# A change to a kernel

A Trainium2 kernel in Tile for eight cores. Each change is traced through the code before it is run; then its result is given, and at the end why.

## The inputs

From the reference program:

~~~python
kernel_name = 'mk_xattn_seq_d1_seqx_r8_237627'
_drawn_inputs = setup_float32
def setup_float32(seed: int=0):
    np.random.seed(seed)
    _w = jnp.asarray
    def _rec_inputs():
        import jax
        import jax.numpy as jnp
        _rk = jax.random.key(0)
        x = -0.0002928 + 1 * jax.random.normal(jax.random.fold_in(_rk, 1), (64, 64, 256), jnp.float32)
        _lenS = 64 - jax.random.randint(jax.random.fold_in(_rk, 7), (64,), 0, max(1, 64 // 4) + 1, jnp.int32)
        _lenS2 = 64 - jax.random.randint(jax.random.fold_in(_rk, 8), (64,), 0, max(1, 64 // 4) + 1, jnp.int32)
        _ctx_2048P = jax.random.normal(jax.random.fold_in(_rk, 11), (64, 16, 256), jnp.float32)
        _ctx_2048c = jax.random.dirichlet(jax.random.fold_in(_rk, 511), 0.3 * jnp.ones((16,), jnp.float32), (64, 64))
        _ctx_2048t = jnp.einsum('bsk,bkd->bsd', _ctx_2048c, _ctx_2048P)
        _ctx_2048t = _ctx_2048t * jax.lax.rsqrt(jnp.mean(jnp.square(_ctx_2048t)) + 1e-12) * 0.953939
        ctx_2048 = -1.39393e-06 + 0.999914 * (_ctx_2048t + 0.3 * jax.random.normal(jax.random.fold_in(_rk, 611), (64, 64, 256), jnp.float32))
        return (x, ctx_2048)
    x, ctx_2048 = _rec_inputs()
    def _L0_xattn_setup():
        import jax, jax.numpy as jnp
        import numpy as np
        N, C, S, S2, H, CTX = (4, 64, 256, 256, 8, 64)
        EPS = 1e-05
        key = jax.random.key(0)
        ks = jax.random.split(key, 6)
        sd = lambda fan: 1.0 / np.sqrt(fan)
        return {'input': jax.random.normal(ks[0], (N, C, S), jnp.float32), 'context': jax.random.normal(ks[1], (N, CTX, S2), jnp.float32), 'gamma': jnp.ones((C,), jnp.float32), 'beta': jnp.zeros((C,), jnp.float32), 'Wq': jax.random.normal(ks[2], (C * H, C), jnp.float32) * sd(C), 'bq': jnp.zeros((C * H,), jnp.float32), 'Wkv': jax.random.normal(ks[3], (C * H * 2, CTX), jnp.float32) * sd(CTX), 'bkv': jnp.zeros((C * H * 2,), jnp.float32), 'Wo': jax.random.normal(ks[4], (C, C * H), jnp.float32) * sd(C * H), 'bo': jnp.zeros((C,), jnp.float32)}
    _L0_xattn_all = _L0_xattn_setup()
    _L0_xattn_in = {k: v for k, v in _L0_xattn_all.items() if k in ('gamma', 'beta', 'Wq', 'bq', 'Wkv', 'bkv', 'Wo', 'bo')}
    del _L0_xattn_all
    return {'x': x, 'ctx_2048': ctx_2048, 'L0_xattn_gamma': _L0_xattn_in['gamma'], 'L0_xattn_beta': _L0_xattn_in['beta'], 'L0_xattn_Wq': _L0_xattn_in['Wq'], 'L0_xattn_bq': _L0_xattn_in['bq'], 'L0_xattn_Wkv': _L0_xattn_in['Wkv'], 'L0_xattn_bkv': _L0_xattn_in['bkv'], 'L0_xattn_Wo': _L0_xattn_in['Wo'], 'L0_xattn_bo': _L0_xattn_in['bo']}
def setup_float32(seed=0):
    import zlib
    import numpy as np
    out = dict(_drawn_inputs(seed))
    spreads = {'L0_xattn_gamma': (1.0, 0.2),
     'L0_xattn_beta': (0.0, 0.1),
     'L0_xattn_bq': (0.0, 0.1),
     'L0_xattn_bkv': (0.0, 0.1),
     'L0_xattn_bo': (0.0, 0.1)}
    factors = {}
    for name, (base, spread) in spreads.items():
        noise = np.random.default_rng([zlib.crc32(name.encode()), seed]).standard_normal(out[name].shape)
        drawn = base * np.exp(spread * noise) if base else spread * noise
        out[name] = jnp.asarray(drawn.astype(out[name].dtype))
    for name, factor in factors.items():
        out[name] = (out[name] * factor).astype(out[name].dtype)
    return out
def setup_inputs():
    return {k: jnp.asarray(v).astype(jnp.bfloat16) for k, v in setup_float32(0).items()}
~~~

## The kernel

This version passes the check below.

~~~python
from contextlib import ExitStack
from concourse import bass, mybir
BF16 = mybir.dt.bfloat16
F32 = mybir.dt.float32
ALU = mybir.AluOpType
ACTF = mybir.ActivationFunctionType
ENG = mybir.EngineType
CORES = ("core_a", "core_b", "hbm")
def input_shard_spec():
    return {"x": (CORES, None, None), "ctx_2048": (CORES, None, None)}
def col2(v):
    a = v[:]
    return bass.AP(tensor=a.tensor, offset=a.offset, ap=[[0, 2], [1, 64], [1, 1]])
def kernel(tc, ins, outs):
    nc = tc.nc
    x, ctx = ins["x"], ins["ctx_2048"]
    gamma, beta = ins["L0_xattn_gamma"], ins["L0_xattn_beta"]
    wq, bq = ins["L0_xattn_Wq"], ins["L0_xattn_bq"]
    wkv, bkv = ins["L0_xattn_Wkv"], ins["L0_xattn_bkv"]
    wo, bo = ins["L0_xattn_Wo"], ins["L0_xattn_bo"]
    out = outs[0]
    with ExitStack() as es:
        const = es.enter_context(tc.sbuf_pool(name="const", bufs=1))
        work = es.enter_context(tc.sbuf_pool(name="work", bufs=3))
        ps_s = es.enter_context(tc.psum_pool(name="ps_s", bufs=2))
        ps_z = es.enter_context(tc.psum_pool(name="ps_z", bufs=1))
        ps_b = es.enter_context(tc.psum_pool(name="ps_b", bufs=1))
        es.enter_context(tc.manual_schedule(engines={ENG.PE, ENG.DVE, ENG.Activation, ENG.SP, ENG.Pool}))
        x_sb = const.tile([128, 4, 256], BF16, name="x_sb")
        nc.sync.dma_start(out=x_sb[:, 0, :], in_=x[0:2].rearrange("t c s -> (t c) s"))
        nc.sync.dma_start(out=x_sb[:, 1:4, :], in_=x[2:8].rearrange("(j t) c s -> (t c) j s", t=2))
        wq_sb = const.tile([128, 4, 64], BF16, name="wq_sb")
        nc.sync.dma_start(out=wq_sb[:], in_=wq[:, :].rearrange("(h p) c -> p h c", p=128))
        wk_sb = const.tile([128, 4, 64], BF16, name="wk_sb")
        nc.sync.dma_start(out=wk_sb[:], in_=wkv[0:512, :].rearrange("(h p) c -> p h c", p=128))
        gb_sb = const.tile([128, 2], BF16, name="gb_sb")
        nc.sync.dma_start(out=gb_sb[:, 0:1], in_=col2(gamma))
        ctxd = const.tile([128, 8, 256], BF16, name="ctxd")
        for dup in range(2):
            nc.sync.dma_start(out=ctxd[64 * dup : 64 * dup + 64, 0:2], in_=ctx[0:2].rearrange("b d s -> d b s"))
        for dup in range(2):
            nc.sync.dma_start(out=ctxd[64 * dup : 64 * dup + 64, 2:8], in_=ctx[2:8].rearrange("b d s -> d b s"))
        wv_sb = const.tile([128, 4, 64], BF16, name="wv_sb")
        nc.sync.dma_start(out=wv_sb[:], in_=wkv[512:1024, :].rearrange("(h p) c -> p h c", p=128))
        wo_sb = const.tile([64, 512], BF16, name="wo_sb")
        nc.sync.dma_start(out=wo_sb[:], in_=wo[:, :])
        bq_sb = const.tile([128, 4], BF16, name="bq_sb")
        beta_sb = const.tile([128, 64], BF16, name="beta_sb")
        nc.gpsimd.dma_start(out=beta_sb[:], in_=bass.AP(tensor=beta[:].tensor, offset=beta[:].offset, ap=[[0, 128], [1, 64]]))
        nc.gpsimd.dma_start(out=bq_sb[:], in_=bq[:].rearrange("(h p) -> p h", p=128))
        bv_sb = const.tile([128, 4], BF16, name="bv_sb")
        nc.sync.dma_start(out=bv_sb[:], in_=bkv[512:1024].rearrange("(h p) -> p h", p=128))
        nc.sync.dma_start(out=gb_sb[:, 1:2], in_=col2(bo))
        one = const.tile([128, 1], F32, name="one")
        nc.vector.memset(one[:, 0:1], 1.0)
        half = const.tile([128, 3], F32, name="half")
        nc.gpsimd.memset(half[:], -0.5)
        junk = const.tile([128, 256], BF16, name="junk")
        nc.scalar.activation(out=junk[:, 0:1], in_=one[:, 0:1], func=ACTF.Exp)
        warm = const.tile([128, 512], BF16, name="warm")
        nc.vector.memset(warm[:], 1.0)
        blk = const.tile([128, 3, 128], F32, name="blk")
        nc.vector.memset(blk[:], 0.0)
        nc.vector.memset(blk[0:64, 0, :], 1.0 / 16384)
        nc.vector.memset(blk[64:128, 1, :], 1.0 / 16384)
        nc.vector.memset(blk[0:64, 2, 0:64], 1.0 / 16384)
        nc.vector.memset(blk[64:128, 2, 64:128], 1.0 / 16384)
        a_sb = [const.tile([128, 2, 2, 128], BF16, name=f"a_sb{hq}") for hq in range(2)]
        nc.gpsimd.memset(a_sb[0][:], 0.0)
        nc.gpsimd.memset(a_sb[1][:], 0.0)
        ident = const.tile([128, 128], BF16, name="ident")
        nc.gpsimd.memset(ident[:], 1.0)
        nc.gpsimd.affine_select(
            out=ident[:], in_=ident[:], pattern=[[-1, 128]], compare_op=ALU.is_equal,
            fill=0.0, base=0, channel_multiplier=1,
        )
        ctxT = const.tile([128, 8, 2, 65], BF16, name="ctxT")
        nc.gpsimd.memset(ctxT[:, :, :, 64:65], 1.0)
        w_ps = ps_s.tile([128, 2, 512], F32, name="s_ps")
        small = w_ps[:, 1, 0:32]
        a_ps = ps_z.tile([128, 2, 512], F32, name="z_ps")
        pair = ps_b.tile([128, 2, 512], F32, name="pair")
        bank = [pair[:, i, :] for i in range(2)]
        def spin(n, w=512):
            for _ in range(n):
                nc.tensor.matmul(bank[1][:, 0:w], lhsT=warm[:, 0:128], rhs=warm[:, 0:w], start=True, stop=True)
        st = const.tile([128, 4, 2], F32, name="st")
        sm = const.tile([128, 5, 2], F32, name="sm")
        m2 = const.tile([128, 5], F32, name="m2")
        nv = const.tile([128, 5], F32, name="nv")
        rs = const.tile([128, 5], F32, name="rs")
        nm = const.tile([128, 5], F32, name="nm")
        gbf = const.tile([128, 2], F32, name="gbf")
        qb_t = const.tile([128, 4, 64], F32, name="qb_t")
        qb_f = const.tile([128, 4], F32, name="qb_f")
        qb_b = const.tile([128, 4], BF16, name="qb_b")
        gs = [[const.tile([128, 2, 2, 256], BF16, name=f"g{j}_{hq}") for hq in range(2)] for j in range(4)]
        nb = const.tile([128, 2, 4], F32, name="nb")
        us = const.tile([128, 8], F32, name="us")
        xn = const.tile([128, 4, 256], BF16, name="xn")
        junk2 = const.tile([128, 256], BF16, name="junk2")
        def square(j):
            nc.scalar.activation(out=junk[:], in_=x_sb[:, j, :], func=ACTF.Square, accum_out=st[:, j, 1:2])
        def total(j):
            nc.vector.tensor_scalar(
                out=junk2[:], in0=x_sb[:, j, :], scalar1=1.0, scalar2=0.0, op0=ALU.mult, op1=ALU.add, accum_out=st[:, j, 0:1],
            )
        def fold(hp):
            for par in range(2):
                r = slice(64 * par, 64 * par + 64)
                for t in range(2):
                    nc.tensor.matmul(
                        a_ps[64 * t : 64 * t + 64, par, 64 * hp : 64 * hp + 64],
                        lhsT=wq_sb[r, hp, :], rhs=wk_sb[r, hp, :], start=True, stop=True,
                    )
        def fold_out(hq, t, eng):
            r = slice(64 * t, 64 * t + 64)
            dst = a_sb[hq][r, t].rearrange("p h (a d) -> p a h d", a=2)
            src = a_ps[r, :, 128 * hq : 128 * hq + 128].rearrange("p a (h d) -> p a h d", h=2)
            if eng is nc.scalar:
                nc.scalar.activation(out=dst, in_=src, func=ACTF.Identity, scale=gbf[r, 0:1])
            else:
                nc.vector.tensor_scalar(out=dst, in0=src, scalar1=gbf[r, 0:1], scalar2=None, op0=ALU.mult)
        def colsum(hq):
            for hi in range(2):
                c = 16 + 2 * hq + hi
                nc.tensor.matmul(small[:, c : c + 1], lhsT=a_sb[hq][:, 0, hi, :], rhs=warm[:, 0:1], start=True, stop=True)
        def first(t, hq, bk):
            for hi in range(2):
                nc.tensor.matmul(bank[bk][:, 256 * hi : 256 * hi + 256], lhsT=a_sb[hq][:, t, hi, :], rhs=x_sb[:, 0, :], start=True, stop=True)
        def first_out(t, hq, bk):
            nc.vector.scalar_tensor_tensor(
                out=gs[0][hq][:, t], in0=bank[bk].rearrange("p (h q) -> p h q", h=2), scalar=rs[:, t : t + 1],
                in1=nb[:, t, 2 * hq : 2 * hq + 2].unsqueeze(2).to_broadcast([128, 2, 256]), op0=ALU.mult, op1=ALU.add,
            )
        def moments(c):
            nc.vector.tensor_copy(out=sm[:, c, :], in_=small[:, 2 * c.start : 2 * c.stop].rearrange("p (i k) -> p i k", k=2))
            yield
            nc.vector.tensor_tensor(out=m2[:, c], in0=sm[:, c, 0], in1=sm[:, c, 0], op=ALU.mult)
            yield
            nc.vector.tensor_tensor(out=nv[:, c], in0=sm[:, c, 1], in1=m2[:, c], op=ALU.subtract)
            yield
            nc.vector.tensor_scalar(out=nv[:, c], in0=nv[:, c], scalar1=0.0, scalar2=1e-5, op0=ALU.max, op1=ALU.add)
            nc.gpsimd.tensor_tensor(out=rs[:, c], in0=nv[:, c], in1=half[:, 0 : c.stop - c.start], op=ALU.pow)
            yield
        def moments(c):
            nc.vector.tensor_copy(out=sm[:, c, :], in_=small[:, 2 * c.start : 2 * c.stop].rearrange("p (i k) -> p i k", k=2))
            yield
            nc.vector.tensor_tensor(out=m2[:, c], in0=sm[:, c, 0], in1=sm[:, c, 0], op=ALU.mult)
            yield
            nc.vector.tensor_tensor(out=nv[:, c], in0=sm[:, c, 1], in1=m2[:, c], op=ALU.subtract)
            yield
            nc.vector.tensor_scalar(out=nv[:, c], in0=nv[:, c], scalar1=0.0, scalar2=1e-5, op0=ALU.max, op1=ALU.add)
            nc.gpsimd.tensor_tensor(out=rs[:, c], in0=nv[:, c], in1=half[:, 0 : c.stop - c.start], op=ALU.pow)
            yield
        def context(b0, b1, c_ps):
            n = 2 * (b1 - b0)
            c_ps = c_ps[:, 0 : 64 * n].rearrange("p (i d) -> p i d", d=64)
            for i in range(n):
                b, kt = b0 + i // 2, i % 2
                nc.tensor.transpose(c_ps[:, i, :], ctxd[64:128, b, 128 * kt : 128 * kt + 128], ident[64:128, 64:128])
            nc.vector.tensor_copy(out=ctxT[:, b0:b1, :, 0:64], in_=c_ps.rearrange("p (b k) d -> p b k d", k=2))
        spin(5)
        for j in range(4):
            square(j)
        total(0)
        nc.gpsimd.tensor_tensor(out=qb_t[:], in0=wq_sb[:], in1=beta_sb[:].unsqueeze(1).to_broadcast([128, 4, 64]), op=ALU.mult)
        total(1)
        for t in range(2):
            nc.tensor.matmul(small[:, 2 * t : 2 * t + 2], lhsT=blk[:, t, :], rhs=st[:, 0, :], start=True, stop=True)
        spin(1)
        for hp in range(4):
            fold(hp)
        total(2)
        m = moments(slice(0, 2))
        next(m)
        total(3)
        next(m)
        nc.vector.tensor_reduce(out=qb_f[:], in_=qb_t[:], op=ALU.add, axis=mybir.AxisListType.X)
        next(m)
        nc.vector.tensor_tensor(out=qb_b[:], in0=qb_f[:], in1=bq_sb[:], op=ALU.add)
        nc.vector.tensor_copy(out=gbf[:, 0:1], in_=gb_sb[:, 0:1])
        next(m)
        fold_out(0, 0, nc.scalar)
        fold_out(1, 0, nc.scalar)
        fold_out(0, 1, nc.scalar)
        fold_out(1, 1, nc.scalar)
        nc.tensor.matmul(small[:, 4:10], lhsT=blk[:, 2, :], rhs=st[:, 1:4, :].rearrange("p a b -> p (a b)"), start=True, stop=True)
        for hp in range(4):
            for par in range(2):
                r = slice(64 * par, 64 * par + 64)
                nc.tensor.matmul(small[r, 12 + hp : 13 + hp], lhsT=wk_sb[r, hp, :], rhs=qb_b[r, hp : hp + 1], start=True, stop=True)
        colsum(0)
        first(0, 0, 0)
        m = moments(slice(2, 5))
        next(m)
        nc.vector.tensor_copy(out=us[:, 0:6], in_=small[:, 12:18])
        next(m)
        nc.vector.scalar_tensor_tensor(out=nm[:, 0:2], in0=sm[:, 0:2, 0], scalar=-1.0, in1=rs[:, 0:2], op0=ALU.mult, op1=ALU.mult)
        next(m)
        for t in range(2):
            nc.vector.scalar_tensor_tensor(
                out=nb[:, t, 0:2], in0=us[:, 4:6], scalar=nm[:, t : t + 1], in1=us[:, 0:2], op0=ALU.mult, op1=ALU.add,
            )
        next(m)
        first_out(0, 0, 0)
        colsum(1)
        first(0, 1, 1)
        c_ps = ps_z.tile([128, 2, 512], F32, name="z_ps")
        context(0, 2, c_ps[:, 0, :].bitcast(BF16))
        nc.vector.tensor_copy(out=us[:, 6:8], in_=small[:, 18:20])
        for t in range(2):
            nc.vector.scalar_tensor_tensor(
                out=nb[:, t, 2:4], in0=us[:, 6:8], scalar=nm[:, t : t + 1], in1=us[:, 2:4], op0=ALU.mult, op1=ALU.add,
            )
        first_out(0, 1, 1)
        nc.gpsimd.tensor_tensor(out=nm[:, 2:5], in0=sm[:, 2:5, 0], in1=rs[:, 2:5], op=ALU.mult)
        for j in range(1, 4):
            nc.gpsimd.tensor_scalar(
                out=xn[:, j, :], in0=x_sb[:, j, :], scalar1=rs[:, j + 1 : j + 2], scalar2=nm[:, j + 1 : j + 2],
                op0=ALU.mult, op1=ALU.subtract,
            )
        woT = const.tile([128, 4, 64], BF16, name="woT")
        bt_sb = const.tile([128, 4, 64], BF16, name="bt_sb")
        ob = const.tile([128, 1], F32, name="ob")
        turned = pair[:, 1, 256:512].bitcast(BF16)
        def out_weights():
            w = turned[:, 0:256].rearrange("p (h c) -> p h c", c=64)
            for hp in range(4):
                nc.tensor.transpose(w[:, hp, :], wo_sb[:, 128 * hp : 128 * hp + 128], ident[0:64, 0:64])
            nc.vector.tensor_copy(out=woT[:], in_=w)
        def out_fold():
            f = pair[:, 0, 256:512].rearrange("p (h c) -> p h c", c=64)
            for hp in range(4):
                for par in range(2):
                    r = slice(64 * par, 64 * par + 64)
                    nc.tensor.matmul(f[r, hp, :], lhsT=wv_sb[r, hp, :], rhs=woT[r, hp, :], start=True, stop=True)
            nc.vector.tensor_copy(out=bt_sb[:], in_=f)
            o = pair[:, 0, 256:257]
            for hp in range(4):
                for t in range(2):
                    nc.tensor.matmul(o[64 * t : 64 * t + 64, :], lhsT=woT[:, hp, :], rhs=bv_sb[:, hp : hp + 1], start=hp == 0, stop=hp == 3)
            nc.vector.tensor_copy(out=gbf[:, 1:2], in_=gb_sb[:, 1:2])
            nc.vector.tensor_tensor(out=ob[:], in0=o, in1=gbf[:, 1:2], op=ALU.add)
        res = [const.tile([128, 256], BF16, name=f"res{j}") for j in range(4)]
        every = [const.tile([128, 8, 256], BF16, name=f"every{j}") for j in range(4)]
        zt = [const.tile([128, 4, 256], BF16, name=f"zt{b}") for b in range(8)]
        p_t, z_t, zn_t = {}, {}, {}
        def scores(n):
            u, kt = n // 2, n % 2
            b, hq = u // 2, u % 2
            s_ps = ps_s.tile([128, 2, 512], F32, name="s_ps")
            for par in range(2):
                r = slice(64 * par, 64 * par + 64)
                nc.tensor.matmul(
                    s_ps[:, par, :], lhsT=ctxd[r, b, 128 * kt : 128 * kt + 128],
                    rhs=gs[b // 2][hq][r, b % 2].rearrange("p h q -> p (h q)"), start=True, stop=True,
                )
            p = p_t[n] = work.tile([128, 2, 2, 256], BF16, name="p", bufs=5)
            nc.scalar.activation(
                out=p[:].rearrange("p a h q -> p (a h q)"), in_=s_ps[:].rearrange("p a c -> p (a c)"), func=ACTF.Exp, scale=0.125,
            )
        z_ps, rc_t = {}, {}
        def values(u):
            b = u // 2
            z = z_ps[u] = ps_z.tile([128, 2, 512], F32, name="z_ps")
            for qt in range(2):
                for hi in range(2):
                    for par in range(2):
                        for kt in range(2):
                            c = 65 * (2 * hi + par)
                            nc.tensor.matmul(
                                z[:, qt, c : c + 65], lhsT=p_t[2 * u + kt][:, par, hi, 128 * qt : 128 * qt + 128],
                                rhs=ctxT[:, b, kt, :], start=kt == 0, stop=kt == 1,
                            )
            rc = rc_t[u] = work.tile([128, 2, 4], F32, name="rc")
            nc.vector.reciprocal(out=rc[:], in_=z[:, :, 0:260].rearrange("p t (h d) -> p t h d", d=65)[:, :, :, 64])
        def scale(u):
            zv = z_ps[u][:, :, 0:260].rearrange("p t (h d) -> p t h d", d=65)
            zn = zn_t[u] = work.tile([128, 2, 4, 64], BF16, name="zn")
            nc.vector.tensor_tensor(out=zn[:], in0=zv[:, :, :, 0:64], in1=rc_t[u][:].unsqueeze(3).to_broadcast([128, 2, 4, 64]), op=ALU.mult)
        def turn(u):
            b, hq = u // 2, u % 2
            t_ps = turned.rearrange("p (h q) -> p h q", h=2)
            for qt in range(2):
                for hi in range(2):
                    nc.tensor.transpose(
                        t_ps[:, hi, 128 * qt : 128 * qt + 128],
                        zn_t[u][:, qt, 2 * hi : 2 * hi + 2, :].rearrange("p a d -> p (a d)"), ident[:],
                    )
            nc.vector.tensor_copy(out=zt[b][:, 2 * hq : 2 * hq + 2, :], in_=t_ps)
        def project(j, hp):
            for t in range(2):
                r = slice(64 * t, 64 * t + 64)
                nc.tensor.matmul(bank[t][:, 0:256], lhsT=a_sb[hp // 2][r, t, hp % 2, :], rhs=xn[r, j, :], start=True, stop=True)
        def project_out(j, hp):
            nc.vector.tensor_scalar(out=gs[j][hp // 2][:, :, hp % 2, :], in0=pair[:, :, 0:256], scalar1=us[:, hp : hp + 1], scalar2=None, op0=ALU.add)
        o_v = out[:, :, :].rearrange("(r j t) c s -> j t c r s", r=8, t=2)
        def finish(j, ts=(0, 1)):
            f_ps = pair[:, 0, 256:512]
            for hp in range(4):
                for t in ts:
                    nc.tensor.matmul(f_ps[64 * t : 64 * t + 64, :], lhsT=bt_sb[:, hp, :], rhs=zt[2 * j + t][:, hp, :], start=hp == 0, stop=hp == 3)
            r = slice(64 * ts[0], 64 * ts[-1] + 64)
            nc.vector.scalar_tensor_tensor(out=res[j][r], in0=f_ps[r], scalar=ob[r], in1=x_sb[r, j, :], op0=ALU.add, op1=ALU.add)
        def send(j):
            inc = cc.remote_dma_broadcast_einops(every[j][:], res[j][:], remote_sem=cc.sems[j], repeat="R p f -> S p R f")
            cc.wait_inc(cc.sems[j], inc, acquire=[every[j][:]])
            nc.sync.dma_start(out=o_v[j, 0], in_=every[j][0:64])
            nc.sync.dma_start(out=o_v[j, 1], in_=every[j][64:128])
        with tc.collective(replica_groups=[list(range(8))], shared_outs=[e[:] for e in every], sems=4) as cc:
            scores(0)
            scores(1)
            first(1, 0, 0)
            first_out(1, 0, 0)
            first(1, 1, 1)
            first_out(1, 1, 1)
            scores(2)
            project(1, 0)
            project_out(1, 0)
            for u in range(16):
                if 2 * u + 3 < 32:
                    scores(2 * u + 3)
                values(u)
                scale(u)
                if u >= 1:
                    turn(u - 1)
                if u < 11:
                    project((u + 1) // 4 + 1, (u + 1) % 4)
                    project_out((u + 1) // 4 + 1, (u + 1) % 4)
                if u == 11:
                    out_weights()
                if u == 12:
                    out_fold()
                if u in (12, 13, 14):
                    finish(u - 12)
                    send(u - 12)
                if 2 * u + 4 < 32:
                    scores(2 * u + 4)
                if u == 1:
                    context(2, 4, turned)
                if u == 2:
                    context(4, 8, turned)
            turn(15)
            finish(3)
            send(3)
~~~

## The check

Each version is built for the chip and then run in the instruction-level simulator with its race detector on. The run must end, and the outputs must be finite and agree with the reference within bounds. A version can fail by a data race, a semaphore race, a deadlock, NaN or inf, wrong values, a read of memory that it has not written, or a refusal by the build. The simulator fills memory that was never written with NaN and refuses most reads of bytes that still belong to an earlier tile. Tile gives a tile its slot at its first write; tiles of one tag take their slots in the order in which the code first writes them, while other ready work may be reordered; a deadlock over slots is found when the kernel is built. The race detector takes semaphore waits and drains, with what follows from them, as order. Queue order serves between TensorE's matmuls and transposes, except in the row-tile case below; on another engine it does not order a compute instruction's write after an earlier compute instruction's read, whatever the distance. It also counts as data races, when nothing orders them, two engines on one PSUM bank and 32-partition quadrant, reads included; two matmuls from different row tiles of one tiling mode into one bank and quadrant; and two Pool instructions in which different Q7 cores both read or both write the same 16 partitions, the cores being counted from each operand's start partition. A wait on an engine's compute instruction covers its earlier compute instructions. Most reads of SBUF or PSUM bytes last written under another tensor's name are refused, padding included.

## Change 1, to the kernel above

~~~diff
--- before.py
+++ after.py
@@ -24,17 +24,16 @@
         work = es.enter_context(tc.sbuf_pool(name="work", bufs=3))
         ps_s = es.enter_context(tc.psum_pool(name="ps_s", bufs=2))
         ps_z = es.enter_context(tc.psum_pool(name="ps_z", bufs=1))
-        ps_b = es.enter_context(tc.psum_pool(name="ps_b", bufs=1))
         es.enter_context(tc.manual_schedule(engines={ENG.PE, ENG.DVE, ENG.Activation, ENG.SP, ENG.Pool}))
         x_sb = const.tile([128, 4, 256], BF16, name="x_sb")
         nc.sync.dma_start(out=x_sb[:, 0, :], in_=x[0:2].rearrange("t c s -> (t c) s"))
-        nc.sync.dma_start(out=x_sb[:, 1:4, :], in_=x[2:8].rearrange("(j t) c s -> (t c) j s", t=2))
         wq_sb = const.tile([128, 4, 64], BF16, name="wq_sb")
         nc.sync.dma_start(out=wq_sb[:], in_=wq[:, :].rearrange("(h p) c -> p h c", p=128))
         wk_sb = const.tile([128, 4, 64], BF16, name="wk_sb")
         nc.sync.dma_start(out=wk_sb[:], in_=wkv[0:512, :].rearrange("(h p) c -> p h c", p=128))
         gb_sb = const.tile([128, 2], BF16, name="gb_sb")
         nc.sync.dma_start(out=gb_sb[:, 0:1], in_=col2(gamma))
+        nc.sync.dma_start(out=x_sb[:, 1:4, :], in_=x[2:8].rearrange("(j t) c s -> (t c) j s", t=2))
         ctxd = const.tile([128, 8, 256], BF16, name="ctxd")
         for dup in range(2):
             nc.sync.dma_start(out=ctxd[64 * dup : 64 * dup + 64, 0:2], in_=ctx[0:2].rearrange("b d s -> d b s"))
@@ -78,9 +77,10 @@
         nc.gpsimd.memset(ctxT[:, :, :, 64:65], 1.0)
         w_ps = ps_s.tile([128, 2, 512], F32, name="s_ps")
         small = w_ps[:, 1, 0:32]
-        a_ps = ps_z.tile([128, 2, 512], F32, name="z_ps")
-        pair = ps_b.tile([128, 2, 512], F32, name="pair")
-        bank = [pair[:, i, :] for i in range(2)]
+        early = ExitStack()
+        ps_e = early.enter_context(tc.psum_pool(name="ps_e", bufs=1))
+        bank = [ps_e.tile([128, 512], F32, name=f"bank{i}") for i in range(2)]
+        a_ps = [ps_z.tile([128, 2, 512], F32, name="z_ps"), ps_s.tile([128, 2, 512], F32, name="s_ps")]
         def spin(n, w=512):
             for _ in range(n):
                 nc.tensor.matmul(bank[1][:, 0:w], lhsT=warm[:, 0:128], rhs=warm[:, 0:w], start=True, stop=True)
@@ -110,13 +110,13 @@
                 r = slice(64 * par, 64 * par + 64)
                 for t in range(2):
                     nc.tensor.matmul(
-                        a_ps[64 * t : 64 * t + 64, par, 64 * hp : 64 * hp + 64],
+                        a_ps[hp // 2][64 * t : 64 * t + 64, par, 64 * (hp % 2) : 64 * (hp % 2) + 64],
                         lhsT=wq_sb[r, hp, :], rhs=wk_sb[r, hp, :], start=True, stop=True,
                     )
         def fold_out(hq, t, eng):
             r = slice(64 * t, 64 * t + 64)
             dst = a_sb[hq][r, t].rearrange("p h (a d) -> p a h d", a=2)
-            src = a_ps[r, :, 128 * hq : 128 * hq + 128].rearrange("p a (h d) -> p a h d", h=2)
+            src = a_ps[hq][r, :, 0:128].rearrange("p a (h d) -> p a h d", h=2)
             if eng is nc.scalar:
                 nc.scalar.activation(out=dst, in_=src, func=ACTF.Identity, scale=gbf[r, 0:1])
             else:
@@ -125,12 +125,12 @@
             for hi in range(2):
                 c = 16 + 2 * hq + hi
                 nc.tensor.matmul(small[:, c : c + 1], lhsT=a_sb[hq][:, 0, hi, :], rhs=warm[:, 0:1], start=True, stop=True)
-        def first(t, hq, bk):
+        def first(t, hq, dst):
             for hi in range(2):
-                nc.tensor.matmul(bank[bk][:, 256 * hi : 256 * hi + 256], lhsT=a_sb[hq][:, t, hi, :], rhs=x_sb[:, 0, :], start=True, stop=True)
-        def first_out(t, hq, bk):
+                nc.tensor.matmul(dst[:, 256 * hi : 256 * hi + 256], lhsT=a_sb[hq][:, t, hi, :], rhs=x_sb[:, 0, :], start=True, stop=True)
+        def first_out(t, hq, src):
             nc.vector.scalar_tensor_tensor(
-                out=gs[0][hq][:, t], in0=bank[bk].rearrange("p (h q) -> p h q", h=2), scalar=rs[:, t : t + 1],
+                out=gs[0][hq][:, t], in0=src.rearrange("p (h q) -> p h q", h=2), scalar=rs[:, t : t + 1],
                 in1=nb[:, t, 2 * hq : 2 * hq + 2].unsqueeze(2).to_broadcast([128, 2, 256]), op0=ALU.mult, op1=ALU.add,
             )
         def moments(c):
@@ -161,59 +161,58 @@
                 nc.tensor.transpose(c_ps[:, i, :], ctxd[64:128, b, 128 * kt : 128 * kt + 128], ident[64:128, 64:128])
             nc.vector.tensor_copy(out=ctxT[:, b0:b1, :, 0:64], in_=c_ps.rearrange("p (b k) d -> p b k d", k=2))
         spin(5)
-        for j in range(4):
-            square(j)
+        square(0)
         total(0)
         nc.gpsimd.tensor_tensor(out=qb_t[:], in0=wq_sb[:], in1=beta_sb[:].unsqueeze(1).to_broadcast([128, 4, 64]), op=ALU.mult)
-        total(1)
         for t in range(2):
             nc.tensor.matmul(small[:, 2 * t : 2 * t + 2], lhsT=blk[:, t, :], rhs=st[:, 0, :], start=True, stop=True)
-        spin(1)
+        m = moments(slice(0, 2))
+        next(m)
         for hp in range(4):
             fold(hp)
+        nc.vector.tensor_copy(out=gbf[:, 0:1], in_=gb_sb[:, 0:1])
+        next(m)
+        nc.vector.tensor_reduce(out=qb_f[:], in_=qb_t[:], op=ALU.add, axis=mybir.AxisListType.X)
+        next(m)
+        total(1)
+        next(m)
+        nc.vector.tensor_tensor(out=qb_b[:], in0=qb_f[:], in1=bq_sb[:], op=ALU.add)
         total(2)
-        m = moments(slice(0, 2))
-        next(m)
         total(3)
-        next(m)
-        nc.vector.tensor_reduce(out=qb_f[:], in_=qb_t[:], op=ALU.add, axis=mybir.AxisListType.X)
-        next(m)
-        nc.vector.tensor_tensor(out=qb_b[:], in0=qb_f[:], in1=bq_sb[:], op=ALU.add)
-        nc.vector.tensor_copy(out=gbf[:, 0:1], in_=gb_sb[:, 0:1])
-        next(m)
         fold_out(0, 0, nc.scalar)
+        square(1)
         fold_out(1, 0, nc.scalar)
+        square(2)
+        square(3)
         fold_out(0, 1, nc.scalar)
         fold_out(1, 1, nc.scalar)
-        nc.tensor.matmul(small[:, 4:10], lhsT=blk[:, 2, :], rhs=st[:, 1:4, :].rearrange("p a b -> p (a b)"), start=True, stop=True)
         for hp in range(4):
             for par in range(2):
                 r = slice(64 * par, 64 * par + 64)
                 nc.tensor.matmul(small[r, 12 + hp : 13 + hp], lhsT=wk_sb[r, hp, :], rhs=qb_b[r, hp : hp + 1], start=True, stop=True)
         colsum(0)
-        first(0, 0, 0)
-        m = moments(slice(2, 5))
-        next(m)
+        first(0, 0, bank[0])
+        nc.vector.scalar_tensor_tensor(out=nm[:, 0:2], in0=sm[:, 0:2, 0], scalar=-1.0, in1=rs[:, 0:2], op0=ALU.mult, op1=ALU.mult)
         nc.vector.tensor_copy(out=us[:, 0:6], in_=small[:, 12:18])
-        next(m)
-        nc.vector.scalar_tensor_tensor(out=nm[:, 0:2], in0=sm[:, 0:2, 0], scalar=-1.0, in1=rs[:, 0:2], op0=ALU.mult, op1=ALU.mult)
-        next(m)
         for t in range(2):
             nc.vector.scalar_tensor_tensor(
                 out=nb[:, t, 0:2], in0=us[:, 4:6], scalar=nm[:, t : t + 1], in1=us[:, 0:2], op0=ALU.mult, op1=ALU.add,
             )
-        next(m)
-        first_out(0, 0, 0)
+        first_out(0, 0, bank[0])
         colsum(1)
-        first(0, 1, 1)
-        c_ps = ps_z.tile([128, 2, 512], F32, name="z_ps")
-        context(0, 2, c_ps[:, 0, :].bitcast(BF16))
+        first(0, 1, bank[1])
+        nc.tensor.matmul(small[:, 4:10], lhsT=blk[:, 2, :], rhs=st[:, 1:4, :].rearrange("p a b -> p (a b)"), start=True, stop=True)
+        m = moments(slice(2, 5))
         nc.vector.tensor_copy(out=us[:, 6:8], in_=small[:, 18:20])
+        next(m)
         for t in range(2):
             nc.vector.scalar_tensor_tensor(
                 out=nb[:, t, 2:4], in0=us[:, 6:8], scalar=nm[:, t : t + 1], in1=us[:, 2:4], op0=ALU.mult, op1=ALU.add,
             )
-        first_out(0, 1, 1)
+        next(m)
+        first_out(0, 1, bank[1])
+        next(m)
+        next(m)
         nc.gpsimd.tensor_tensor(out=nm[:, 2:5], in0=sm[:, 2:5, 0], in1=rs[:, 2:5], op=ALU.mult)
         for j in range(1, 4):
             nc.gpsimd.tensor_scalar(
@@ -223,9 +222,8 @@
         woT = const.tile([128, 4, 64], BF16, name="woT")
         bt_sb = const.tile([128, 4, 64], BF16, name="bt_sb")
         ob = const.tile([128, 1], F32, name="ob")
-        turned = pair[:, 1, 256:512].bitcast(BF16)
         def out_weights():
-            w = turned[:, 0:256].rearrange("p (h c) -> p h c", c=64)
+            w = pair[:, 1, 256:512].bitcast(BF16)[:, 0:256].rearrange("p (h c) -> p h c", c=64)
             for hp in range(4):
                 nc.tensor.transpose(w[:, hp, :], wo_sb[:, 128 * hp : 128 * hp + 128], ident[0:64, 0:64])
             nc.vector.tensor_copy(out=woT[:], in_=w)
@@ -281,7 +279,7 @@
             nc.vector.tensor_tensor(out=zn[:], in0=zv[:, :, :, 0:64], in1=rc_t[u][:].unsqueeze(3).to_broadcast([128, 2, 4, 64]), op=ALU.mult)
         def turn(u):
             b, hq = u // 2, u % 2
-            t_ps = turned.rearrange("p (h q) -> p h q", h=2)
+            t_ps = pair[:, 1, 256:512].bitcast(BF16).rearrange("p (h q) -> p h q", h=2)
             for qt in range(2):
                 for hi in range(2):
                     nc.tensor.transpose(
@@ -292,7 +290,7 @@
         def project(j, hp):
             for t in range(2):
                 r = slice(64 * t, 64 * t + 64)
-                nc.tensor.matmul(bank[t][:, 0:256], lhsT=a_sb[hp // 2][r, t, hp % 2, :], rhs=xn[r, j, :], start=True, stop=True)
+                nc.tensor.matmul(pair[:, t, 0:256], lhsT=a_sb[hp // 2][r, t, hp % 2, :], rhs=xn[r, j, :], start=True, stop=True)
         def project_out(j, hp):
             nc.vector.tensor_scalar(out=gs[j][hp // 2][:, :, hp % 2, :], in0=pair[:, :, 0:256], scalar1=us[:, hp : hp + 1], scalar2=None, op0=ALU.add)
         o_v = out[:, :, :].rearrange("(r j t) c s -> j t c r s", r=8, t=2)
@@ -311,11 +309,17 @@
         with tc.collective(replica_groups=[list(range(8))], shared_outs=[e[:] for e in every], sems=4) as cc:
             scores(0)
             scores(1)
-            first(1, 0, 0)
-            first_out(1, 0, 0)
-            first(1, 1, 1)
-            first_out(1, 1, 1)
+            g_ps = ps_z.tile([128, 2, 512], F32, name="z_ps")
+            first(1, 0, g_ps[:, 0, :])
+            first(1, 1, g_ps[:, 1, :])
+            context(0, 2, bank[0].bitcast(BF16))
             scores(2)
+            first_out(1, 0, g_ps[:, 0, :])
+            first_out(1, 1, g_ps[:, 1, :])
+            early.close()
+            ps_b = es.enter_context(tc.psum_pool(name="ps_b", bufs=1))
+            pair = ps_b.tile([128, 2, 512], F32, name="pair")
+            turned = pair[:, 1, 256:512].bitcast(BF16)
             project(1, 0)
             project_out(1, 0)
             for u in range(16):
~~~

### Trace

1. The diff, hunk by hunk.
- Pools: `ps_b` leaves the top; the `x_sb[:, 1:4, :]` load moves behind the `gb_sb[:, 0:1]` load on SP.
- PSUM: `pair` is no longer opened early. New pool `ps_e` holds `bank0` and `bank1` (one 2 KiB bank each). `a_ps` becomes two tiles, one of tag `z_ps` and one of tag `s_ps`.
- `fold`, `fold_out`: indexed by `hp // 2` and `hp % 2`.
- `first`, `first_out`: take a destination or source in place of a bank number.
- Preamble: squares, totals, moments, folds and the `small[:, 4:10]` matmul are reordered; `spin(1)` and the old `c_ps` tile go.
- `out_weights`, `turn`, `project`: name `pair` directly.
- Collective entry: `g_ps` of tag `z_ps`, `context(0, 2, bank[0]...)`, then `early.close()` and a new `ps_b` with `pair` and `turned`.

2. PSUM space. `ps_s` is 2 slots of 4 KiB, or 4 banks; `ps_z` is 2 banks; `ps_e` is 2 banks. That is 8 banks, all that the Trainium skill's PSUM page gives. `ps_b` needs 2 and is opened after `early.close()`. Among the PSUM pools `ps_e` was opened last, so closing it frees the top and `ps_b` fits there.

3. Are slots of `s_ps` in a cycle? First writes in code order: `w_ps` by the two `blk` matmuls into `small`, then `a_ps[1]` by `fold(2)`, then scores 0, 1, 2. `w_ps` and `a_ps[1]` fill both slots. `a_ps[1]` is last read by `fold_out(1, 1, nc.scalar)`, and `w_ps` by the second moments copy and the copy `us[:, 6:8]`. All of these precede `scores(0)` in the code, and none needs a score. `scores(2)` needs the slot of score 0, freed by the Exp on ACT. No cycle.

4. Slots of `z_ps` (one slot): `a_ps[0]` is first written in `fold(0)` and last read in `fold_out(1, 0)`; `g_ps` is written by `first(1, 0, ...)` and last read by `first_out(1, 1, ...)`; then comes `values(0)`. PE issues first(1,0), first(1,1), the transposes and score 2, and DVE issues the context copy and both `first_out`. Each wait points to earlier code. It closes.

5. `fold` by hand. hp=0: `a_ps[0][.., par, 0:64]`; hp=1: `a_ps[0][.., par, 64:128]`; hp=2: `a_ps[1][.., par, 0:64]`; hp=3: `a_ps[1][.., par, 64:128]`. `fold_out(hq, t)` reads `a_ps[hq][r, :, 0:128]` as (a, h, d) with h=2, d=64, so h is `hp % 2` of group hq, and the destination is viewed `p a h d` from (h, (a d)). The values are those of the old layout. Row tile `par` goes to bank `par`, so different row tiles never share a bank here.

6. Does each `next(m)` land? First moments, four yields: before the folds (copy); after the `gbf` copy (square of the mean); after `tensor_reduce` (difference); after `total(1)` (clamp and `pow`). So `rs[:, 0:2]` exists before `nm[:, 0:2]` and `first_out`. Second: after the `us[:, 6:8]` copy, after the `nb` loop, and two after `first_out(0, 1, bank[1])`. Four again, before `nm[:, 2:5]` reads `rs[:, 2:5]`. No call exhausts the generator.

7. Is anything read before it is written? `small[:, 4:10]` needs `st[:, 1:4, :]`: `total(1)` to `total(3)` and `square(1)` to `square(3)` come first. `us[:, 0:6]` reads columns 12 to 17: 12 to 15 come from the `wk_sb` matmuls on both halves, 16 and 17 from `colsum(0)`. `us[:, 6:8]` reads 18 and 19 after `colsum(1)`. `gbf[:, 0:1]` precedes the folds' evacuation, and `qb_b` precedes its matmul. `nb[:, t, 0:2]` and `nb[:, t, 2:4]` are set for both t before the `first_out` that reads them. All closed.

8. Bank of `small`: DVE copies alternate with PE writes in one bank. Tile tracks overlap by bank, so `colsum(1)` waits for the copy `us[:, 0:6]`, and the moved blk matmul is ordered against the copies likewise. PE's first(0,1) behind it feeds only later DVE work, so the wait closes no loop. Every matmul in that bank has `start=True, stop=True`; a cleared bit harms no open group.

9. ACT order: square(0), fold_out(0,0), square(1), fold_out(1,0), and so on. `fold_out(0,0)` needs `gbf` on DVE, issued ahead of `total(1)`. `square(1)` needs only the later x load. No DVE item before `gbf` waits on ACT beyond square(0) through the moments. No cycle.

10. `context(0, 2, bank[0].bitcast(BF16))`: n=4, so 256 bf16 columns of 1024. The transposes write all 256, as unit-step even runs, and the copy reads just those under the name `bank0`. `first_out(0, 0, bank[0])` read the bank earlier on DVE, and Tile orders the overwrite after that read. Its ctxT blocks b=0,1 are read first by `values(0)`, later in the code.

11. Is a whole tile legal where an AP stood? `src.rearrange(...)` and `bank[0].bitcast(BF16)` now act on a tile object, not on a slice such as `pair[:, i, :]`. Elsewhere tiles are mostly indexed with `[:]` first. The programming model does show `tensor.rearrange` on a tensor; `bitcast` on a bare tile is not shown in the printed lines. This stays a small risk of refusal. `dst[:, 256 * hi : ...]` works on either.

12. Bytes of `pair` over `ps_e`. The last users of the old banks are DVE's `first_out(0,1)` for bank1 and the context copy for bank0, both traced before the close. The new tile's first write is `project(1, 0)`; its slot follows the releases of the old tiles. In bank 0 the transposes used row tile 64 and project t=0 uses row tile 0, but the context copy on DVE stands between them as reader, so the release wait orders them. Each read of `pair` follows its own writes: `project_out` reads `[:, :, 0:256]`, both halves projected; `context(2, 4, turned)` reads 256 written columns; `turn(0)` writes all 512.

13. Closure names: `pair` and `turned` are locals of `kernel`, assigned before the first call of `project`, `turn`, `out_weights`, `out_fold` or `finish`. `context(2, 4, turned)` at u=1 comes after. `bank` is not used after the close.

14. Score inputs: scores 0 to 3 use `gs[0][hq][:, 0]`, written in the preamble; score 4, at the end of u=0, uses `gs[0][0][:, 1]` from `first_out(1, 0, ...)`, traced earlier. Score 8, at the end of u=2, needs project(1,0) and (1,1), already done. The middle and last trips (u=8, u=15) have unchanged indices, and `send` is untouched.

15. Weighing. Slots, banks, written bytes and generator counts all close. The riskiest new access is `pair` over the closed `ps_e`; the context copy before `early.close()` and the slot release close it. What remains is the tile-object `bitcast`, or the pool opened inside the collective, being refused by the build. The forecast is a pass.

Verdict before the run: it passes the check (chance of passing: 83 in 100).

### Result

The version passed the check.

## Why change 1 passed

A near version deadlocked:

~~~text
concourse.bass_interp.DeadlockException: Deadlock detected!
Tile z_ps_360 (needed by I-361, InstMatmult from kernel.py::269) is waiting for a slot of tag 'z_ps' (without tag= or offset=, a tile's tag is its name) of pool 'ps_z' (bufs=1); all of that tag's slots are held by z_ps_326.
If the tiles on a line above must be live at the same time, raise bufs= for their tag or give some of them another tag.
Core 0, ins I-313, BassTilePoolBoundary (release boundary of pool ps_e) from kernel.py::318 deadlocked waiting for instruction I-595, InstMatmult from kernel.py::292 to complete in instruction I-313
[cut]
~~~

From that version to this one:

~~~diff
--- before.py
+++ after.py
@@ -119,7 +119,7 @@
             src = a_ps[hq][r, :, 0:128].rearrange("p a (h d) -> p a h d", h=2)
             if eng is nc.scalar:
-                nc.scalar.activation(out=dst, in_=src, func=ACTF.Identity, scale=gb_sb[r, 0:1])
+                nc.scalar.activation(out=dst, in_=src, func=ACTF.Identity, scale=gbf[r, 0:1])
             else:
-                nc.vector.tensor_scalar(out=dst, in0=src, scalar1=gb_sb[r, 0:1], scalar2=None, op0=ALU.mult)
+                nc.vector.tensor_scalar(out=dst, in0=src, scalar1=gbf[r, 0:1], scalar2=None, op0=ALU.mult)
         def colsum(hq):
             for hi in range(2):
@@ -171,4 +171,5 @@
         for hp in range(4):
             fold(hp)
+        nc.vector.tensor_copy(out=gbf[:, 0:1], in_=gb_sb[:, 0:1])
         next(m)
         nc.vector.tensor_reduce(out=qb_f[:], in_=qb_t[:], op=ALU.add, axis=mybir.AxisListType.X)
@@ -290,5 +291,5 @@
             for t in range(2):
                 r = slice(64 * t, 64 * t + 64)
-                nc.tensor.matmul(bank[t][:, 0:256], lhsT=a_sb[hp // 2][r, t, hp % 2, :], rhs=xn[r, j, :], start=True, stop=True)
+                nc.tensor.matmul(pair[:, t, 0:256], lhsT=a_sb[hp // 2][r, t, hp % 2, :], rhs=xn[r, j, :], start=True, stop=True)
         def project_out(j, hp):
             nc.vector.tensor_scalar(out=gs[j][hp // 2][:, :, hp % 2, :], in0=pair[:, :, 0:256], scalar1=us[:, hp : hp + 1], scalar2=None, op0=ALU.add)
~~~

The fragile place is the hand-over of PSUM: `ps_s` (4 banks), `ps_z` (2) and `ps_e` (2) fill all 8, so `pair` can only take the two banks that `early.close()` gives back. The close gives `ps_e` back only when the accesses to its tiles are done: in the near version's message the "release boundary of pool ps_e" waits for such an access.

The passing `project` writes `pair[:, t, 0:256]`. So the last uses of the old banks, `first_out(0, 1, bank[1])` and the `context(0, 2, bank[0].bitcast(BF16))` copy, stand before the close, and each `project_out` reads bytes just written under the name `pair`.

The near version wrote `bank[t][:, 0:256]` there. I-313, the boundary, then waited for I-595, a matmul of kernel.py::292, while I-361 waited for the `z_ps` slot held by z_ps_326. Counted from the last hunk's header, line 292 of the near version is the matmul into `bank[t]`, so I-595 is a `project` matmul traced after the close. I-361, with a lower number on the same engine, lacks its slot and holds I-595 back; the lines that tie z_ps_326 to the boundary are cut, so that last link is likely only. The original kernel could use `bank` there because `bank` was a view of `pair`, in a pool that stayed open to the end. Tile found the deadlock while building, so nothing reached a chip. The two `gbf` hunks play no part in that message.

The trace in hindsight. The forecast was right. Step 13 decided it with "`bank` is not used after the close", supported by step 12's last users of the two banks. Step 4 is false: `a_ps[0]` is not "last read in `fold_out(1, 0)`". The signature is `fold_out(hq, t, eng)`, so (1, 0) reads `a_ps[1]`; the last read of `a_ps[0]` is `fold_out(0, 1, nc.scalar)`. That read still precedes `g_ps`, so the slot argument stands. The pass settles step 11's doubt over `bitcast` on a bare tile, and step 15's doubt over opening a pool inside the collective. Step 12's release order rested on an unprinted builder rule, which the near version's message bears out.

To carry over. When a change closes a PSUM pool early to hand its banks to another pool, search every helper called after the close for the old tile names: one leftover use makes the release wait on an instruction that comes later in the code.
